# A change to a kernel

A Trainium2 kernel in Tile for eight cores. Each change is traced through the code before it is run; then its result is given, and at the end why.

## The inputs

From the reference program:

~~~python
kernel_name = 'mk_metaformer_d1_conv_nchw512_r4_e4b340'
~~~

The reference program's inputs, by name, type and shape, before any split over the cores:

~~~text
x: bfloat16 [16, 128, 32, 32]
L0_conv_Wq: bfloat16 [8, 128, 16]
L0_conv_Wk: bfloat16 [8, 128, 16]
L0_conv_Wv: bfloat16 [8, 128, 16]
L0_conv_Wproj: bfloat16 [128, 128]
L0_conv_bproj: bfloat16 [128]
L0_ffn_w_gating: bfloat16 [128, 16]
L0_ffn_w1: bfloat16 [16, 128, 512]
L0_ffn_w2: bfloat16 [16, 512, 128]
~~~

## The kernel

This version passes the check below.

~~~python
import numpy as np
import concourse.bass as bass
from concourse import mybir
F32 = mybir.dt.float32
BF = mybir.dt.bfloat16
U32 = mybir.dt.uint32
ALU = mybir.AluOpType
ACTF = mybir.ActivationFunctionType
AX = mybir.AxisListType
def input_shard_spec():
    return {"x": (("core_a", "core_b", "hbm"), None, None, None)}
def _consts():
    import ml_dtypes
    k = np.arange(128)
    ident = np.eye(128)
    upper = (k[:, None] < k[None, :]).astype(np.float32)
    ones = np.ones((128, 128))
    sel = (k[:, None] == 32 * (k[None, :] // 32) + 16).astype(np.float32)
    iota = np.tile(np.arange(256)[None, :], (128, 1))
    cb = np.concatenate([ident, upper, ones, sel, iota], axis=1).astype(ml_dtypes.bfloat16)
    ebase = np.tile(256.0 * np.arange(16)[None, :], (128, 1))
    kb = (k % 32 == 16).astype(np.float32)[:, None]
    mhalf = np.full((128, 8), -0.5)
    cf = np.concatenate([ebase, kb, mhalf], axis=1).astype(np.float32)
    return cb, cf
def kernel(tc, ins, outs):
    nc = tc.nc
    out = outs[0]
    x = ins["x"]
    cbn, cfn = _consts()
    cb_d = nc.inline_tensor(cbn, name="cbn")
    cf_d = nc.inline_tensor(cfn, name="cfn")
    from contextlib import ExitStack
    with ExitStack() as es:
        cp = es.enter_context(tc.sbuf_pool(name="const", bufs=1))
        bp = es.enter_context(tc.sbuf_pool(name="batch", bufs=2))
        pp = es.enter_context(tc.sbuf_pool(name="pexp", bufs=3))
        wp = es.enter_context(tc.sbuf_pool(name="work", bufs=2))
        dp = es.enter_context(tc.tile_pool(name="dram", bufs=1, space=bass.MemoryType.DRAM))
        psS = es.enter_context(tc.psum_pool(name="psS", bufs=2))
        psO = es.enter_context(tc.psum_pool(name="psO", bufs=2))
        psM = es.enter_context(tc.psum_pool(name="psM", bufs=2))
        X = [bp.tile([128, 1024], BF, name="X") for _ in range(2)]
        cb = cp.tile([128, 768], BF, name="cb")
        cf = cp.tile([128, 25], F32, name="cf")
        wst = cp.tile([128, 3, 8, 16], BF, name="wst")
        wqk = cp.tile([128, 2, 8, 32], BF, name="wqk")
        wpr = cp.tile([128, 2, 128], BF, name="wpr")
        wgb = cp.tile([128, 16], BF, name="wgb")
        w1 = cp.tile([128, 16, 512], BF, name="w1")
        w2 = cp.tile([128, 16, 4, 128], BF, name="w2")
        wgf = cp.tile([128, 16], F32, name="wgf")
        zrow = cp.tile([128, 128], BF, name="zrow")
        wsum = cp.tile([128, 16], F32, name="wsum")
        nc.gpsimd.memset(wqk[:], 0.0)
        nc.gpsimd.memset(wpr[:], 0.0)
        nc.gpsimd.memset(zrow[:], 0.0)
        for hh in range(2):
            nc.sync.dma_start(out=X[0][:, hh * 512:(hh + 1) * 512], in_=x[0].rearrange("c h w -> c (h w)")[:, hh * 512:(hh + 1) * 512])
        nc.scalar.dma_start(out=cb[:], in_=cb_d[:])
        for i, n in enumerate(("L0_conv_Wq", "L0_conv_Wk", "L0_conv_Wv")):
            (nc.scalar, nc.sync, nc.sync)[i].dma_start(out=wst[:, i], in_=ins[n].rearrange("h c d -> c h d"))
        nc.scalar.dma_start(out=cf[:], in_=cf_d[:])
        nc.sync.dma_start(out=X[1][:], in_=x[1].rearrange("c h w -> c (h w)"))
        nc.sync.dma_start(out=wgb[:], in_=ins["L0_ffn_w_gating"][:, :])
        for hg in range(2):
            for h in range(4):
                r = (hg * 4 + h) * 16
                nc.sync.dma_start(out=wpr[32 * h:32 * h + 16, hg, :], in_=ins["L0_conv_Wproj"][r:r + 16, :])
        nc.sync.dma_start(out=wpr[16:17, 0, :], in_=ins["L0_conv_bproj"][None, :])
        ident, upper, ones, sel, iota = (cb[:, 0:128], cb[:, 128:256], cb[:, 256:384], cb[:, 384:512], cb[:, 512:768])
        ebase, kb, mhalf = cf[:, 0:16], cf[:, 16:17], cf[:, 17:25]
        nc.gpsimd.tensor_copy(wqk[:, :, :, 0:16], wst[:, 0:2])
        nc.gpsimd.tensor_copy(wgf[:], wgb[:])
        nc.scalar.preload_act_table_set("natural_log_exp_and_others")
        def late_loads(after):
            for hh in range(2):
                d = nc.sync.dma_start(out=w1[:, hh * 8:hh * 8 + 8], in_=ins["L0_ffn_w1"][hh * 8:hh * 8 + 8].rearrange("e d h -> d e h"))
                tc.add_manual_dep(d.ins, after.ins.name, mybir.DependencyInfo(mybir.DependencyClass.Sync, mybir.DependencyReason.DATA), reason="late")
            for hh in range(2):
                d = nc.sync.dma_start(out=w2[:, hh * 8:hh * 8 + 8], in_=ins["L0_ffn_w2"][hh * 8:hh * 8 + 8].rearrange("e (p t) d -> p e t d", t=4))
                tc.add_manual_dep(d.ins, after.ins.name, mybir.DependencyInfo(mybir.DependencyClass.Sync, mybir.DependencyReason.DATA), reason="late")
        vaug = []
        for b in range(2):
            va = bp.tile([128, 8, 8, 32], BF, name="vaug")
            (nc.vector if b == 0 else nc.gpsimd).memset(va[:, :, :, 16:32], 1.0)
            vaug.append(va)
        def mtile(shape, dt, name="m"):
            return psM.tile(shape, dt, name="m")
        qT, kT, XT = [None, None], [None, None], [None, None]
        def rstd_of(mv, n, eps, name, use_act):
            ve = wp.tile([128, n], F32, name=name + "v")
            nc.vector.tensor_scalar(out=ve[:], in0=mv[:, :, 1], scalar1=eps, scalar2=None, op0=ALU.add)
            rs = wp.tile([128, n], F32, name=name + "r")
            if use_act:
                nc.scalar.activation(out=rs[:], in_=ve[:], func=ACTF.Ln)
                nc.scalar.activation(out=rs[:], in_=rs[:], func=ACTF.Exp, scale=-0.5)
            else:
                nc.gpsimd.tensor_tensor(out=rs[:], in0=ve[:], in1=mhalf[:, 0:n], op=ALU.pow)
            return rs
        def prologue(b):
            def pt(dt, name):
                t = psS.tile([128, 2, 512], F32, name="s")
                return t
            tp = mtile([128, 1024], BF)
            for j in range(8):
                nc.tensor.transpose(tp[:, j * 128:(j + 1) * 128], X[b][:, j * 128:(j + 1) * 128], ident)
            XT[b] = bp.tile([128, 8, 128], BF, name="XT")
            nc.vector.tensor_copy(XT[b][:].rearrange("p j c -> p (j c)"), tp[:])
            st = wp.tile([128, 8, 6], F32, name="st")
            mv = wp.tile([128, 8, 2], F32, name="mv")
            for j in range(8):
                nc.vector.bn_stats(out=st[:, j, :], in_=XT[b][:, j, :])
                nc.vector.bn_aggr(out=mv[:, j, :], in_=st[:, j, :])
            rs = rstd_of(mv, 8, 1e-6, "p", b == 0)
            xs = bp.tile([128, 8, 128], BF, name="xs")
            for j in range(8):
                nc.vector.tensor_scalar(out=xs[:, j, :], in0=XT[b][:, j, :], scalar1=mv[:, j, 0:1], scalar2=rs[:, j:j + 1], op0=ALU.subtract, op1=ALU.mult)
            xsf = xs[:].rearrange("p j c -> p (j c)")
            qT[b] = bp.tile([128, 2, 1024], BF, name="qT")
            kT[b] = bp.tile([128, 2, 1024], BF, name="kT")
            for hg in range(2):
                for which in range(2):
                    for c in range(2):
                        ps = mtile([128, 512], F32)
                        nc.tensor.matmul(ps[:], lhsT=wqk[:, which, hg * 4:hg * 4 + 4, :].rearrange("p h d -> p (h d)"), rhs=xsf[:, c * 512:(c + 1) * 512], start=True, stop=True)
                        if which == 0:
                            nc.vector.tensor_scalar(out=qT[b][:, hg, c * 512:(c + 1) * 512], in0=ps[:], scalar1=0.25, scalar2=None, op0=ALU.mult)
                        else:
                            nc.vector.tensor_scalar(out=kT[b][:, hg, c * 512:(c + 1) * 512], in0=ps[:], scalar1=kb, scalar2=None, op0=ALU.add)
            for jj in range(2):
                ps = mtile([128, 4, 8, 16], F32)
                for j in range(4):
                    nc.tensor.matmul(ps[:, j].rearrange("p h d -> p (h d)"), lhsT=xs[:, jj * 4 + j, :], rhs=wst[:, 2].rearrange("p h d -> p (h d)"), start=True, stop=True)
                nc.vector.tensor_copy(vaug[b][:, jj * 4:jj * 4 + 4, :, 0:16], ps[:])
        On = {}
        x1T, x1c, tn, lg, mv2, rs2 = {}, {}, {}, {}, {}, {}
        def norm_o(b, tcn, hg, ops):
            osb = wp.tile([128, 512], BF, name="osb")
            nc.vector.tensor_copy(osb[:], ops[:])
            den = mtile([128, 512], F32)
            nc.tensor.matmul(den[:], lhsT=sel, rhs=osb[:], start=True, stop=True)
            o = wp.tile([128, 512], BF, name="On%d" % hg)
            rc = wp.tile([128, 512], F32, name="rc")
            nc.vector.reciprocal(rc[:], den[:])
            nc.vector.tensor_tensor(out=o[:], in0=osb[:], in1=rc[:], op=ALU.mult)
            On[b, tcn, hg] = o
        def post(b, tcn):
            if tcn == 0:
                x1T[b] = bp.tile([128, 8, 128], F32, name="x1T")
                x1c[b] = bp.tile([128, 1024], F32, name="x1c")
                tn[b] = bp.tile([128, 8, 128], BF, name="tn")
                lg[b] = bp.tile([128, 8, 16], F32, name="lg")
                mv2[b] = bp.tile([128, 8, 2], F32, name="mv2")
                rs2[b] = bp.tile([128, 8], F32, name="rs2")
            o = [On[b, tcn, 0], On[b, tcn, 1]]
            j0 = tcn * 4
            pa = mtile([128, 512], F32)
            for hg in range(2):
                nc.tensor.matmul(pa[:], lhsT=wpr[:, hg, :], rhs=o[hg][:], start=(hg == 0), stop=(hg == 1))
            nc.vector.tensor_tensor(out=x1T[b][:, j0:j0 + 4, :].rearrange("p j c -> p (j c)"), in0=pa[:], in1=XT[b][:, j0:j0 + 4, :].rearrange("p j c -> p (j c)"), op=ALU.add)
            pb = mtile([128, 4, 128], F32)
            for j in range(4):
                for hg in range(2):
                    nc.tensor.matmul(pb[:, j, :], lhsT=o[hg][:, j * 128:(j + 1) * 128], rhs=wpr[:, hg, :], start=(hg == 0), stop=(hg == 1))
            nc.vector.tensor_tensor(out=x1c[b][:, tcn * 512:(tcn + 1) * 512], in0=pb[:].rearrange("p j c -> p (j c)"), in1=X[b][:, tcn * 512:(tcn + 1) * 512], op=ALU.add)
            st = wp.tile([128, 4, 6], F32, name="st2")
            for j in range(4):
                nc.vector.bn_stats(out=st[:, j, :], in_=x1T[b][:, j0 + j, :])
                nc.vector.bn_aggr(out=mv2[b][:, j0 + j, :], in_=st[:, j, :])
            ve = wp.tile([128, 4], F32, name="ve2")
            nc.vector.tensor_scalar(out=ve[:], in0=mv2[b][:, j0:j0 + 4, 1], scalar1=1e-5, scalar2=None, op0=ALU.add)
            nc.gpsimd.tensor_tensor(out=rs2[b][:, j0:j0 + 4], in0=ve[:], in1=mhalf[:, 0:4], op=ALU.pow)
            for j in range(j0, j0 + 4):
                nc.vector.tensor_scalar(out=tn[b][:, j, :], in0=x1T[b][:, j, :], scalar1=mv2[b][:, j, 0:1], scalar2=rs2[b][:, j:j + 1], op0=ALU.subtract, op1=ALU.mult)
            pl = mtile([128, 4, 16], F32)
            for j in range(4):
                nc.tensor.matmul(pl[:, j, :], lhsT=x1c[b][:, (j0 + j) * 128:(j0 + j + 1) * 128], rhs=wgf[:], start=True, stop=True)
            nc.vector.tensor_copy(lg[b][:, j0:j0 + 4, :], pl[:])
        def bc(ap, shape):
            return ap.unsqueeze(2).to_broadcast(shape)
        def moe(b):
            S3 = [128, 8, 16]
            v = nc.vector
            mean = mv2[b][:, :, 0]
            t0 = wp.tile(S3, F32, name="g0")
            v.tensor_tensor(out=t0[:], in0=wsum[:].unsqueeze(1).to_broadcast(S3), in1=bc(mean, S3), op=ALU.mult)
            l2 = wp.tile(S3, F32, name="g1")
            v.tensor_tensor(out=l2[:], in0=lg[b][:], in1=t0[:], op=ALU.subtract)
            m1 = wp.tile([128, 8], F32, name="m1")
            v.tensor_reduce(out=m1[:], in_=l2[:], axis=AX.X, op=ALU.max)
            d = wp.tile(S3, F32, name="gd")
            v.tensor_tensor(out=d[:], in0=l2[:], in1=bc(m1[:], S3), op=ALU.subtract)
            mk = wp.tile([128, 8, 2, 16], BF, name="mk")
            v.tensor_scalar(out=mk[:, :, 0, :], in0=d[:], scalar1=0.0, scalar2=None, op0=ALU.is_ge)
            d2 = wp.tile(S3, F32, name="gd2")
            v.scalar_tensor_tensor(out=d2[:], in0=mk[:, :, 0, :], scalar=-1e30, in1=d[:], op0=ALU.mult, op1=ALU.add)
            m2 = wp.tile([128, 8], F32, name="m2")
            v.tensor_reduce(out=m2[:], in_=d2[:], axis=AX.X, op=ALU.max)
            v.tensor_tensor(out=mk[:, :, 1, :], in0=d2[:], in1=bc(m2[:], S3), op=ALU.is_ge)
            dr = wp.tile(S3, F32, name="gdr")
            v.tensor_tensor(out=dr[:], in0=d[:], in1=bc(rs2[b][:], S3), op=ALU.mult)
            ee = wp.tile(S3, F32, name="gee")
            nc.scalar.activation(out=ee[:], in_=dr[:], func=ACTF.Exp)
            m2r = wp.tile([128, 8], F32, name="m2r")
            v.tensor_tensor(out=m2r[:], in0=m2[:], in1=rs2[b][:], op=ALU.mult)
            e2 = wp.tile([128, 8], F32, name="e2")
            nc.scalar.activation(out=e2[:], in_=m2r[:], func=ACTF.Exp)
            z = wp.tile([128, 8], F32, name="z")
            v.tensor_reduce(out=z[:], in_=ee[:], axis=AX.X, op=ALU.add)
            dn = wp.tile([128, 8], F32, name="dn")
            v.scalar_tensor_tensor(out=dn[:], in0=z[:], scalar=1e-9, in1=e2[:], op0=ALU.mult, op1=ALU.add)
            v.tensor_scalar(out=dn[:], in0=dn[:], scalar1=1.0, scalar2=None, op0=ALU.add)
            gg = wp.tile([128, 2, 8], F32, name="gg")
            v.reciprocal(gg[:, 0, :], dn[:])
            v.tensor_tensor(out=gg[:, 1, :], in0=gg[:, 0, :], in1=e2[:], op=ALU.mult)
            pos = mtile([128, 9, 32], F32)
            v8 = mk[:].rearrange("p j k e -> p j (k e)")
            nc.tensor.matmul(pos[:, 0:8, :], lhsT=upper, rhs=v8, start=True, stop=False, skip_group_check=True)
            for j in range(7):
                n = 7 - j
                nc.tensor.matmul(pos[:, j + 1:8, :], lhsT=ones, rhs=v8[:, j, :].unsqueeze(1).to_broadcast([128, n, 32]), start=False, stop=(j == 6), skip_group_check=True)
            for j in range(8):
                nc.tensor.matmul(pos[:, 8, :], lhsT=ones, rhs=v8[:, j, :], start=False, stop=(j == 7), skip_group_check=True)
            pv = wp.tile([128, 9, 2, 16], F32, name="pv")
            v.tensor_copy(pv[:].rearrange("p j k e -> p j (k e)"), pos[:])
            cnt = wp.tile([128, 16], F32, name="cnt")
            v.tensor_scalar(out=cnt[:], in0=pv[:, 8, 0, :], scalar1=256.0, scalar2=None, op0=ALU.min)
            v.tensor_tensor(out=pv[:, 0:8, 1, :], in0=pv[:, 0:8, 1, :], in1=cnt[:].unsqueeze(1).to_broadcast(S3), op=ALU.add)
            pm = wp.tile([128, 2, 8, 16], F32, name="pm")
            for k in range(2):
                v.scalar_tensor_tensor(out=pm[:, k], in0=pv[:, 0:8, k, :], scalar=1.0, in1=mk[:, :, k, :], op0=ALU.add, op1=ALU.mult)
            pc = wp.tile(S3, F32, name="pc")
            v.tensor_tensor(out=pc[:], in0=pm[:, 0], in1=pm[:, 1], op=ALU.add)
            v.tensor_scalar(out=pc[:], in0=pc[:], scalar1=-1.0, scalar2=None, op0=ALU.add)
            gt = wp.tile([128, 2, 8, 16], F32, name="gt")
            for k in range(2):
                v.tensor_tensor(out=gt[:, k], in0=mk[:, :, k, :], in1=bc(gg[:, k, :], S3), op=ALU.mult)
            gs = wp.tile(S3, F32, name="gs")
            v.tensor_tensor(out=gs[:], in0=gt[:, 0], in1=gt[:, 1], op=ALU.add)
            ixf = wp.tile([128, 2, 8], F32, name="ixf")
            for k in range(2):
                q = wp.tile(S3, F32, name="ixa")
                v.tensor_scalar(out=q[:], in0=pv[:, 0:8, k, :], scalar1=255.5, scalar2=1e6, op0=ALU.is_ge, op1=ALU.mult)
                v.tensor_tensor(out=q[:], in0=q[:], in1=pv[:, 0:8, k, :], op=ALU.add)
                v.tensor_tensor(out=q[:], in0=q[:], in1=ebase.unsqueeze(1).to_broadcast(S3), op=ALU.add)
                v.tensor_tensor(out=q[:], in0=q[:], in1=mk[:, :, k, :], op=ALU.mult)
                v.tensor_reduce(out=ixf[:, k, :], in_=q[:], axis=AX.X, op=ALU.add)
            ix = wp.tile([128, 2, 8], U32, name="ix")
            v.tensor_scalar(out=ix[:], in0=ixf[:], scalar1=4096.0, scalar2=None, op0=ALU.min)
            yield
            eo_d = dp.tile([4224, 128], BF, name="eo%d" % b)
            nc.gpsimd.dma_start(out=eo_d[4096:4224, :], in_=zrow[:])
            xg = bp.tile([128, 16, 256], BF, name="xg")
            for ep in range(8):
                C = wp.tile([128, 8, 2, 256], BF, name="C")
                for j in range(8):
                    for i in range(2):
                        e = ep * 2 + i
                        v.tensor_scalar(out=C[:, j, i, :], in0=iota, scalar1=pc[:, j, e:e + 1], scalar2=gs[:, j, e:e + 1], op0=ALU.is_equal, op1=ALU.mult)
                    if j % 2 == 1:
                        yield
                ps = mtile([128, 512], F32)
                for j in range(8):
                    nc.tensor.matmul(ps[:], lhsT=tn[b][:, j, :], rhs=C[:, j].rearrange("p i c -> p (i c)"), start=(j == 0), stop=(j == 7))
                v.tensor_copy(xg[:, 2 * ep:2 * ep + 2, :].rearrange("p i c -> p (i c)"), ps[:])
                yield
                for i in range(2):
                    e = ep * 2 + i
                    hT = wp.tile([128, 4, 256], BF, name="hT")
                    for hh in range(2):
                        ph = mtile([128, 2, 256], F32)
                        for q in range(2):
                            h = hh * 2 + q
                            nc.tensor.matmul(ph[:, q, :], lhsT=w1[:, e].rearrange("p (c t) -> p t c", t=4)[:, h, :], rhs=xg[:, e, :], start=True, stop=True)
                        v.tensor_scalar(out=hT[:, 2 * hh:2 * hh + 2, :], in0=ph[:], scalar1=0.0, scalar2=None, op0=ALU.max)
                        yield
                    po = mtile([128, 2, 128], F32)
                    for s in range(2):
                        for h in range(4):
                            nc.tensor.matmul(po[:, s, :], lhsT=hT[:, h, s * 128:(s + 1) * 128], rhs=w2[:, e, h, :], start=(h == 0), stop=(h == 3))
                    eo = wp.tile([128, 2, 128], BF, name="eo")
                    v.tensor_copy(eo[:], po[:])
                    nc.sync.dma_start(out=eo_d[e * 256:(e + 1) * 256, :].rearrange("(s p) d -> p s d", p=128), in_=eo[:])
                    yield
            G = bp.tile([128, 8, 2, 128], BF, name="G")
            for j in range(8):
                for k in range(2):
                    nc.gpsimd.indirect_dma_start(out=G[:, j, k, :], out_offset=None, in_=eo_d[:], in_offset=bass.IndirectOffsetOnAxis(ap=ix[:, k, j:j + 1], axis=0))
                yield
            fin = bp.tile([128, 1024], BF, name="fin")
            for c in range(2):
                pf = mtile([128, 4, 128], F32)
                for j in range(4):
                    for k in range(2):
                        nc.tensor.matmul(pf[:, j, :], lhsT=G[:, c * 4 + j, k, :], rhs=ident, start=(k == 0), stop=(k == 1))
                v.tensor_tensor(out=fin[:, c * 512:(c + 1) * 512], in0=pf[:].rearrange("p j c -> p (j c)"), in1=x1c[b][:, c * 512:(c + 1) * 512], op=ALU.add)
                yield
            every = cp.tile([128, 8, 1024], BF, name="every")
            with tc.collective(replica_groups=[list(range(8))], shared_outs=[every[:]], sems=1) as cc:
                (recv,) = cc.sems
                cc.remote_dma_broadcast_einops(every[:], fin[:], remote_sem=recv, repeat="R p f -> S p R f")
                cc.wait_inc(recv, 16, acquire=[every[:]])
            nc.sync.dma_start(out=out.rearrange("(r b) c h w -> b c r (h w)", b=2)[b], in_=every[:])
            yield
        prologue(0)
        ws = mtile([128, 16], F32)
        onesf = cp.tile([128, 128], F32, name="onesf")
        nc.gpsimd.memset(onesf[:], 1.0)
        nc.tensor.matmul(ws[:], lhsT=onesf[:], rhs=wgf[:], start=True, stop=True)
        nc.vector.tensor_copy(wsum[:], ws[:])
        blocks = [(b, t, hg, s, h) for b in range(2) for t in range(2) for hg in range(2) for s in range(8) for h in range(4)]
        groups = [blocks[i:i + 2] for i in range(0, len(blocks), 2)]
        P = {}
        O = {}
        def emit_S(g):
            ps = psS.tile([128, 2, 512], F32, name="s")
            for i, (b, t, hg, s, h) in enumerate(groups[g]):
                nc.tensor.matmul(ps[:, i, :], lhsT=kT[b][32 * h:32 * h + 32, hg, s * 128:(s + 1) * 128], rhs=qT[b][32 * h:32 * h + 32, hg, t * 512:(t + 1) * 512], start=True, stop=True)
            n = len(groups[g])
            p = pp.tile([128, 2, 512], BF, name="P")
            a = nc.scalar.activation(out=p[:, 0:n, :], in_=ps[:, 0:n, :], func=ACTF.Exp)
            if g == 4:
                late_loads(a)
            P[g] = p
        def emit_AV(g):
            p = P.pop(g)
            for i, (b, t, hg, s, h) in enumerate(groups[g]):
                if s == 0 and h == 0:
                    O[b, t, hg] = psO.tile([128, 512], F32, name="o")
                o = O[b, t, hg]
                nc.tensor.matmul(o[32 * h:32 * h + 32, :], lhsT=vaug[b][:, s, hg * 4 + h, :], rhs=p[:, i, :], start=(s == 0), stop=(s == 7))
                if s == 7 and h == 3:
                    norm_o(b, t, hg, O.pop((b, t, hg)))
                    if hg == 1:
                        post(b, t)
        filler = iter(())
        ng = len(groups)
        emit_S(0)
        emit_S(1)
        for g in range(ng):
            if g + 2 < ng:
                emit_S(g + 2)
            emit_AV(g)
            if g == 6:
                prologue(1)
            if g == 66:
                filler = moe(0)
            for _ in range(2):
                next(filler, None)
        for _ in filler:
            pass
        for _ in moe(1):
            pass
~~~

## The check

Each version is built for the chip and then run in the instruction-level simulator with its race detector on. The run must end, and the outputs must be finite and agree with the reference within bounds. A version can fail by a data race, a semaphore race, a deadlock, NaN or inf, wrong values, a read of memory that it has not written, or a refusal by the build. The simulator fills memory that was never written with NaN and refuses most reads of bytes that still belong to an earlier tile. Tile gives a tile its slot at its first write; tiles of one tag take their slots in the order in which the code first writes them, while other ready work may be reordered; a deadlock over slots is found when the kernel is built.

## Change 1, to the kernel above

~~~diff
--- before.py
+++ after.py
@@ -37,9 +37,9 @@
         pp = es.enter_context(tc.sbuf_pool(name="pexp", bufs=3))
         wp = es.enter_context(tc.sbuf_pool(name="work", bufs=2))
         dp = es.enter_context(tc.tile_pool(name="dram", bufs=1, space=bass.MemoryType.DRAM))
-        psS = es.enter_context(tc.psum_pool(name="psS", bufs=2))
-        psO = es.enter_context(tc.psum_pool(name="psO", bufs=2))
-        psM = es.enter_context(tc.psum_pool(name="psM", bufs=2))
+        psS = es.enter_context(tc.psum_pool(name="psS", bufs=3))
+        psO = es.enter_context(tc.psum_pool(name="psO", bufs=1))
+        psM = es.enter_context(tc.psum_pool(name="psM", bufs=1))
         X = [bp.tile([128, 1024], BF, name="X") for _ in range(2)]
         cb = cp.tile([128, 768], BF, name="cb")
         cf = cp.tile([128, 25], F32, name="cf")
@@ -50,11 +50,9 @@
         w1 = cp.tile([128, 16, 512], BF, name="w1")
         w2 = cp.tile([128, 16, 4, 128], BF, name="w2")
         wgf = cp.tile([128, 16], F32, name="wgf")
-        zrow = cp.tile([128, 128], BF, name="zrow")
         wsum = cp.tile([128, 16], F32, name="wsum")
         nc.gpsimd.memset(wqk[:], 0.0)
         nc.gpsimd.memset(wpr[:], 0.0)
-        nc.gpsimd.memset(zrow[:], 0.0)
         for hh in range(2):
             nc.sync.dma_start(out=X[0][:, hh * 512:(hh + 1) * 512], in_=x[0].rearrange("c h w -> c (h w)")[:, hh * 512:(hh + 1) * 512])
         nc.scalar.dma_start(out=cb[:], in_=cb_d[:])
@@ -85,8 +83,20 @@
             va = bp.tile([128, 8, 8, 32], BF, name="vaug")
             (nc.vector if b == 0 else nc.gpsimd).memset(va[:, :, :, 16:32], 1.0)
             vaug.append(va)
-        def mtile(shape, dt, name="m"):
-            return psM.tile(shape, dt, name="m")
+        wide = [True]
+        def mtile(shape, dt):
+            if wide[0]:
+                n = 1
+                for v in shape[1:]:
+                    n *= v
+                t = psS.tile([128, 2048 if dt == BF else 1024], dt, name="s")
+                ap = t[:, 0:n]
+                if len(shape) == 3:
+                    ap = ap.rearrange("p (a b) -> p a b", a=shape[1])
+                elif len(shape) == 4:
+                    ap = ap.rearrange("p (a b c) -> p a b c", a=shape[1], b=shape[2])
+                return ap
+            return psM.tile(shape, dt, name="m")[:]
         qT, kT, XT = [None, None], [None, None], [None, None]
         def rstd_of(mv, n, eps, name, use_act):
             ve = wp.tile([128, n], F32, name=name + "v")
@@ -99,14 +109,14 @@
                 nc.gpsimd.tensor_tensor(out=rs[:], in0=ve[:], in1=mhalf[:, 0:n], op=ALU.pow)
             return rs
         def prologue(b):
-            def pt(dt, name):
-                t = psS.tile([128, 2, 512], F32, name="s")
-                return t
             tp = mtile([128, 1024], BF)
             for j in range(8):
                 nc.tensor.transpose(tp[:, j * 128:(j + 1) * 128], X[b][:, j * 128:(j + 1) * 128], ident)
+                if j == 3:
+                    yield
             XT[b] = bp.tile([128, 8, 128], BF, name="XT")
             nc.vector.tensor_copy(XT[b][:].rearrange("p j c -> p (j c)"), tp[:])
+            yield
             st = wp.tile([128, 8, 6], F32, name="st")
             mv = wp.tile([128, 8, 2], F32, name="mv")
             for j in range(8):
@@ -128,16 +138,16 @@
                             nc.vector.tensor_scalar(out=qT[b][:, hg, c * 512:(c + 1) * 512], in0=ps[:], scalar1=0.25, scalar2=None, op0=ALU.mult)
                         else:
                             nc.vector.tensor_scalar(out=kT[b][:, hg, c * 512:(c + 1) * 512], in0=ps[:], scalar1=kb, scalar2=None, op0=ALU.add)
+                        yield
             for jj in range(2):
                 ps = mtile([128, 4, 8, 16], F32)
                 for j in range(4):
                     nc.tensor.matmul(ps[:, j].rearrange("p h d -> p (h d)"), lhsT=xs[:, jj * 4 + j, :], rhs=wst[:, 2].rearrange("p h d -> p (h d)"), start=True, stop=True)
                 nc.vector.tensor_copy(vaug[b][:, jj * 4:jj * 4 + 4, :, 0:16], ps[:])
+                yield
         On = {}
         x1T, x1c, tn, lg, mv2, rs2 = {}, {}, {}, {}, {}, {}
-        def norm_o(b, tcn, hg, ops):
-            osb = wp.tile([128, 512], BF, name="osb")
-            nc.vector.tensor_copy(osb[:], ops[:])
+        def norm_o(b, tcn, hg, osb):
             den = mtile([128, 512], F32)
             nc.tensor.matmul(den[:], lhsT=sel, rhs=osb[:], start=True, stop=True)
             o = wp.tile([128, 512], BF, name="On%d" % hg)
@@ -145,6 +155,7 @@
             nc.vector.reciprocal(rc[:], den[:])
             nc.vector.tensor_tensor(out=o[:], in0=osb[:], in1=rc[:], op=ALU.mult)
             On[b, tcn, hg] = o
+            yield
         def post(b, tcn):
             if tcn == 0:
                 x1T[b] = bp.tile([128, 8, 128], F32, name="x1T")
@@ -159,11 +170,15 @@
             for hg in range(2):
                 nc.tensor.matmul(pa[:], lhsT=wpr[:, hg, :], rhs=o[hg][:], start=(hg == 0), stop=(hg == 1))
             nc.vector.tensor_tensor(out=x1T[b][:, j0:j0 + 4, :].rearrange("p j c -> p (j c)"), in0=pa[:], in1=XT[b][:, j0:j0 + 4, :].rearrange("p j c -> p (j c)"), op=ALU.add)
+            yield
             pb = mtile([128, 4, 128], F32)
             for j in range(4):
                 for hg in range(2):
                     nc.tensor.matmul(pb[:, j, :], lhsT=o[hg][:, j * 128:(j + 1) * 128], rhs=wpr[:, hg, :], start=(hg == 0), stop=(hg == 1))
+                if j == 1:
+                    yield
             nc.vector.tensor_tensor(out=x1c[b][:, tcn * 512:(tcn + 1) * 512], in0=pb[:].rearrange("p j c -> p (j c)"), in1=X[b][:, tcn * 512:(tcn + 1) * 512], op=ALU.add)
+            yield
             st = wp.tile([128, 4, 6], F32, name="st2")
             for j in range(4):
                 nc.vector.bn_stats(out=st[:, j, :], in_=x1T[b][:, j0 + j, :])
@@ -175,8 +190,11 @@
                 nc.vector.tensor_scalar(out=tn[b][:, j, :], in0=x1T[b][:, j, :], scalar1=mv2[b][:, j, 0:1], scalar2=rs2[b][:, j:j + 1], op0=ALU.subtract, op1=ALU.mult)
             pl = mtile([128, 4, 16], F32)
             for j in range(4):
+                if j == 2:
+                    yield
                 nc.tensor.matmul(pl[:, j, :], lhsT=x1c[b][:, (j0 + j) * 128:(j0 + j + 1) * 128], rhs=wgf[:], start=True, stop=True)
             nc.vector.tensor_copy(lg[b][:, j0:j0 + 4, :], pl[:])
+            yield
         def bc(ap, shape):
             return ap.unsqueeze(2).to_broadcast(shape)
         def moe(b):
@@ -249,22 +267,43 @@
             ix = wp.tile([128, 2, 8], U32, name="ix")
             v.tensor_scalar(out=ix[:], in0=ixf[:], scalar1=4096.0, scalar2=None, op0=ALU.min)
             yield
-            eo_d = dp.tile([4224, 128], BF, name="eo%d" % b)
-            nc.gpsimd.dma_start(out=eo_d[4096:4224, :], in_=zrow[:])
+            eo_d = eo_ds[b]
             xg = bp.tile([128, 16, 256], BF, name="xg")
+            if b == 0:
+                xi_d = xi_ds[b]
+                scs = []
+                for k in range(2):
+                    for j in range(8):
+                        tg = wp.tile([128, 128], BF, name="tg", bufs=4)
+                        v.tensor_scalar(out=tg[:], in0=tn[b][:, j, :], scalar1=gg[:, k, j:j + 1], scalar2=None, op0=ALU.mult)
+                        d = nc.gpsimd.indirect_dma_start(out=xi_d[0:4096, :], out_offset=bass.IndirectOffsetOnAxis(ap=ix[:, k, j:j + 1], axis=0), in_=tg[:], in_offset=None, bounds_check=4095, oob_is_err=False)
+                        for q in scs:
+                            tc.declare_no_dep(d.ins, q.ins, reason="scatters write distinct rows")
+                        scs.append(d)
+                    yield
             for ep in range(8):
-                C = wp.tile([128, 8, 2, 256], BF, name="C")
-                for j in range(8):
-                    for i in range(2):
-                        e = ep * 2 + i
-                        v.tensor_scalar(out=C[:, j, i, :], in0=iota, scalar1=pc[:, j, e:e + 1], scalar2=gs[:, j, e:e + 1], op0=ALU.is_equal, op1=ALU.mult)
-                    if j % 2 == 1:
-                        yield
-                ps = mtile([128, 512], F32)
-                for j in range(8):
-                    nc.tensor.matmul(ps[:], lhsT=tn[b][:, j, :], rhs=C[:, j].rearrange("p i c -> p (i c)"), start=(j == 0), stop=(j == 7))
-                v.tensor_copy(xg[:, 2 * ep:2 * ep + 2, :].rearrange("p i c -> p (i c)"), ps[:])
-                yield
+                if b == 0:
+                    xr = wp.tile([128, 2, 2, 128], BF, name="xr", bufs=3)
+                    d = nc.sync.dma_start(out=xr[:].rearrange("p e s d -> p (e s) d"), in_=xi_d[ep * 512:(ep + 1) * 512, :].rearrange("(q p) d -> p q d", p=128))
+                    for q in scs:
+                        tc.add_manual_dep(d.ins, q.ins.name, mybir.DependencyInfo(mybir.DependencyClass.Sync, mybir.DependencyReason.DATA), reason="scattered rows")
+                    ps = mtile([128, 512], BF)
+                    for q in range(4):
+                        nc.tensor.transpose(ps[:, q * 128:(q + 1) * 128], xr[:, q // 2, q % 2, :], ident)
+                    v.tensor_copy(xg[:, 2 * ep:2 * ep + 2, :].rearrange("p i c -> p (i c)"), ps[:])
+                    yield
+                else:
+                    C = wp.tile([128, 8, 2, 256], BF, name="C")
+                    for j in range(8):
+                        for i in range(2):
+                            e = ep * 2 + i
+                            v.tensor_scalar(out=C[:, j, i, :], in0=iota, scalar1=pc[:, j, e:e + 1], scalar2=gs[:, j, e:e + 1], op0=ALU.is_equal, op1=ALU.mult)
+                    ps = mtile([128, 512], F32)
+                    for j in range(8):
+                        nc.tensor.matmul(ps[:], lhsT=tn[b][:, j, :], rhs=C[:, j].rearrange("p i c -> p (i c)"), start=(j == 0), stop=(j == 7))
+                    nc.scalar.activation(out=xg[:, 2 * ep:2 * ep + 2, :].rearrange("p i c -> p (i c)"), in_=ps[:], func=ACTF.Copy)
+                    yield
+            for ep in range(8):
                 for i in range(2):
                     e = ep * 2 + i
                     hT = wp.tile([128, 4, 256], BF, name="hT")
@@ -273,15 +312,20 @@
                         for q in range(2):
                             h = hh * 2 + q
                             nc.tensor.matmul(ph[:, q, :], lhsT=w1[:, e].rearrange("p (c t) -> p t c", t=4)[:, h, :], rhs=xg[:, e, :], start=True, stop=True)
-                        v.tensor_scalar(out=hT[:, 2 * hh:2 * hh + 2, :], in0=ph[:], scalar1=0.0, scalar2=None, op0=ALU.max)
+                        if b == 1 and hh == 0:
+                            nc.scalar.activation(out=hT[:, 2 * hh:2 * hh + 2, :], in_=ph[:], func=ACTF.Relu)
+                        else:
+                            v.tensor_scalar(out=hT[:, 2 * hh:2 * hh + 2, :], in0=ph[:], scalar1=0.0, scalar2=None, op0=ALU.max)
                         yield
-                    po = mtile([128, 2, 128], F32)
-                    for s in range(2):
+                    if i == 0:
+                        po = mtile([128, 4, 128], F32)
+                    for q in range(2):
                         for h in range(4):
-                            nc.tensor.matmul(po[:, s, :], lhsT=hT[:, h, s * 128:(s + 1) * 128], rhs=w2[:, e, h, :], start=(h == 0), stop=(h == 3))
-                    eo = wp.tile([128, 2, 128], BF, name="eo")
-                    v.tensor_copy(eo[:], po[:])
-                    nc.sync.dma_start(out=eo_d[e * 256:(e + 1) * 256, :].rearrange("(s p) d -> p s d", p=128), in_=eo[:])
+                            nc.tensor.matmul(po[:, 2 * i + q, :], lhsT=hT[:, h, q * 128:(q + 1) * 128], rhs=w2[:, e, h, :], start=(h == 0), stop=(h == 3))
+                    if i == 1:
+                        eo = wp.tile([128, 4, 128], BF, name="eo")
+                        v.tensor_copy(eo[:], po[:])
+                        nc.sync.dma_start(out=eo_d[ep * 512:(ep + 1) * 512, :].rearrange("(q p) d -> p q d", p=128), in_=eo[:])
                     yield
             G = bp.tile([128, 8, 2, 128], BF, name="G")
             for j in range(8):
@@ -303,8 +347,18 @@
                 cc.wait_inc(recv, 16, acquire=[every[:]])
             nc.sync.dma_start(out=out.rearrange("(r b) c h w -> b c r (h w)", b=2)[b], in_=every[:])
             yield
-        prologue(0)
+        for _ in prologue(0):
+            pass
         ws = mtile([128, 16], F32)
+        zbig = pp.tile([128, 16, 128], BF, name="zbig", bufs=1)
+        nc.gpsimd.memset(zbig[:], 0.0)
+        xi_ds, eo_ds = {}, {}
+        for b in range(2):
+            eo_ds[b] = dp.tile([4224, 128], BF, name="eo%d" % b)
+            nc.sync.dma_start(out=eo_ds[b][4096:4224, :], in_=zbig[:, 0, :])
+        xi_ds[0] = dp.tile([4096, 128], BF, name="xi0")
+        for q in range(2):
+            nc.sync.dma_start(out=xi_ds[0][q * 2048:(q + 1) * 2048, :].rearrange("(q p) d -> p q d", p=128), in_=zbig[:])
         onesf = cp.tile([128, 128], F32, name="onesf")
         nc.gpsimd.memset(onesf[:], 1.0)
         nc.tensor.matmul(ws[:], lhsT=onesf[:], rhs=wgf[:], start=True, stop=True)
@@ -331,24 +385,45 @@
                 o = O[b, t, hg]
                 nc.tensor.matmul(o[32 * h:32 * h + 32, :], lhsT=vaug[b][:, s, hg * 4 + h, :], rhs=p[:, i, :], start=(s == 0), stop=(s == 7))
                 if s == 7 and h == 3:
-                    norm_o(b, t, hg, O.pop((b, t, hg)))
+                    osb = wp.tile([128, 512], BF, name="osb")
+                    nc.vector.tensor_copy(osb[:], O.pop((b, t, hg))[:])
+                    front.append(norm_o(b, t, hg, osb))
                     if hg == 1:
-                        post(b, t)
-        filler = iter(())
+                        front.append(post(b, t))
+        from collections import deque
+        front, back = deque(), deque()
+        back.append(prologue(1))
+        def step():
+            for dq in (front, back):
+                while dq:
+                    try:
+                        next(dq[0])
+                        return
+                    except StopIteration:
+                        dq.popleft()
         ng = len(groups)
-        emit_S(0)
-        emit_S(1)
-        for g in range(ng):
-            if g + 2 < ng:
-                emit_S(g + 2)
-            emit_AV(g)
-            if g == 6:
-                prologue(1)
-            if g == 66:
-                filler = moe(0)
-            for _ in range(2):
-                next(filler, None)
-        for _ in filler:
-            pass
+        wide[0] = False
+        with tc.manual_schedule(engines={mybir.EngineType.PE}):
+            emit_S(0)
+            emit_S(1)
+            emit_S(2)
+            for g in range(0, ng, 2):
+                if g > 0:
+                    emit_S(g + 2) if g + 2 < ng else None
+                if g + 3 < ng:
+                    emit_S(g + 3)
+                if g > 0:
+                    emit_AV(g - 1)
+                emit_AV(g)
+                step()
+                step()
+                if g == 66:
+                    back.append(moe(0))
+            emit_AV(ng - 1)
+        wide[0] = True
+        while front:
+            step()
         for _ in moe(1):
             pass
+        while back:
+            step()
~~~

### Trace

1. Hunks in the diff's order.
   - Pools: psS goes to 3 slots, psO to 1, psM to 1. `zrow` is removed.
   - `mtile`: with `wide[0]` it takes a 4 KiB psS tile of tag "s" and returns a view. Otherwise it takes psM tag "m".
   - `prologue`, `norm_o` and `post` become generators with yields, some of them between matmuls of one PSUM tile. The copy to `osb` moves to `emit_AV`.
   - `moe`: `eo_d` comes from `eo_ds`. For b == 0, 16 scatters go into `xi_d`, with reads back into `xr` and transposes. For b == 1 the C path stays, evacuated by ScalarE. `po` becomes [128, 4, 128], filled over two experts.
   - After `prologue(0)`: `zbig`, the DRAM tiles and the zero writes.
   - Main loop: `front` and `back` deques, `step()`, PE under `manual_schedule`, `wide` switched to False and later back to True.

2. PSUM space. A psS tile is 2 × 512 × 4 = 4096 bytes, 2 banks, and 3 slots make 6. psO takes 1 and psM takes 1. The total is 8 of the 8 banks. The wide BF shape is 2048 × 2 = 4096 bytes, the same size. No view of `t[:, 0:n]` puts a single matmul across a bank: the widest fp32 outputs are 512 columns, and the bf16 `tp` ends at 2048 bytes. `pos` is 288 columns. Space and banks close.

3. SBUF space, in bytes per partition.
   - const: 53764 (w1, w2 and `every` at 16384 each, the rest small).
   - batch: 43616 × 2 = 87232.
   - work: 25584 × 2 = 51168, plus `tg` 4 × 256 = 1024 and `xr` 3 × 1024 = 3072, giving 55264.
   - pexp: 6144 + 4096 for `zbig` = 10240.
   - The sum is 206500. The Trainium skill's SBUF page gives about 208 KiB usable, 212992 bytes. The margin is about 6.3 KiB, so it fits apart from unusual padding.

4. Who writes the new DRAM bytes? `xi_ds[0]` rows 0..4095 are zeroed by two DMAs of 2048 rows, and `eo_ds[b]` rows 4096..4223 come from `zbig[:, 0, :]`. `zbig` is memset before those DMAs. Scatter indices equal to 4096 exceed `bounds_check=4095` and are dropped. The scatters go to distinct rows: a slot number is unique per expert, and the second choice is offset by `cnt`. `declare_no_dep` therefore removes only orders between disjoint rows, and each `xr` read carries a Sync dependency on all 16 scatters. The scattered row is gated `tn`, as `C` gave. This part closes on data.

5. Can `front` preempt a half-filled psM tile of `back`? `prologue(1)` yields after j == 3 with `tp` open. It has 1 + 1 + 8 + 2 = 12 yields, and two steps run per trip starting at g = 0, so its body is done at g = 12. The first `norm_o` is appended by `emit_AV(15)` at g = 16. Nothing is in `front` earlier, so `prologue(1)` is never interrupted.

6. psO with one slot: group 16 opens the next `O` in `emit_AV(16)`, after `emit_AV(15)` has issued the copy to `osb`. That copy needs the four finished accumulations of eight matmuls each, so PE waits for VectorE and proceeds. This closes. psS in the loop: S tiles run 3 ahead, and S(g+2) needs the slot of S(g-1), whose Exp has only the earlier S matmuls and a P slot before it. The P slot for g+2 is that of P(g-1), which is read by AV(g-1).

7. That last order deserves numbers. At g = 2 the written order is S(4), S(5), AV(1), AV(2). P has 3 slots. P(4) takes the slot of P(1), freed by AV(1), and P(5) takes the slot of P(2), freed by AV(2). On PE, S(4) needs the psS slot of S(1), freed by Exp(1). S(5) needs the slot of S(2), freed by Exp(2), whose P(2) has its own slot. Neither S waits on an Exp that waits on a later AV: Exp(4) waits on AV(1), which is behind S(5) on PE, and S(5) does not need Exp(4). At g = 0 only S(3) follows the first three, and it needs Exp(0). Later, S(6) needs Exp(3), which needs P(0) freed by AV(0), earlier on PE. It closes.

8. When does `moe(0)` run, and with which pool? At g = 64 `emit_AV(63)` appends `norm_o` and `post(0, 1)`, with 1 + 5 yields. Their six steps fill g = 64, 66 and 68. `moe(0)` is appended at g = 66, after that trip's steps, so its first `next` is at g = 70. `wide[0]` is False there, so every `mtile` call takes psM tag "m", one slot. Inside `manual_schedule` PE keeps the written order.

9. Counting the yields of `moe(0)`: 1 after routing, 2 for the scatters, 8 for the `xr` transposes, 2 for the first `ph` pair. The 14th call reaches `if i == 0: po = mtile([128, 4, 128], F32)`. From g = 70 on, 10 steps pass by g = 78. At g = 80 `emit_AV(79)` appends one `norm_o`, which takes one step. The remaining step is the 11th, and g = 82 gives the 12th and 13th. The 14th and 15th fall at g = 84, well inside the loop, which ends at g = 126.

10. Does the single slot hold there? At i == 0, `po` is first written in `po[:, 2 * i + q, :]`, columns of q = 0, 1, so `po` now owns the psM slot. The read that ends `po` is `v.tensor_copy(eo[:], po[:])`, guarded by `if i == 1`. The 15th call, i = 1, hh = 0, runs `ph = mtile([128, 2, 256], F32)` with tag "m" again, and its matmul needs that slot.

11. Following the cycle: the `ph` matmul for e = 1 waits for the release of `po`. That release follows the copy to `eo`. The copy needs the i == 1 matmuls into `po[:, 2..3, :]`, and these read `hT` of e = 1, computed from that very `ph`. They also stand behind `ph` on PE. No reordering of another engine breaks it, because the chain is pure data plus the slot. In the earlier code `po` was copied out within the same expert, before the next `ph`.

12. Would the same code pass elsewhere? In `moe(1)` `wide[0]` is True, so psS offers three slots: `po` keeps one and the `ph` tiles rotate through the others. Only the narrow run of `moe(0)` is affected. `post` keeps `pb` or `pl` open across a yield too, but nothing ahead of it in `front` can take "m" in between, as the deque serves its head first.

13. Forecast. The space sums, zeroed rows and scatter orders hold as far as traced. The circular wait between `po` and the second expert's `ph` in the one-slot psM pool is certain on every schedule and is found while the kernel is built, before any data could go wrong. A deadlock is expected.

Verdict before the run: it deadlocks (chance of passing: 3 in 100).

### Result

The version deadlocked.

~~~text
concourse.bass_interp.DeadlockException: Deadlock detected!
Tile m_1314 (needed by I-1315, InstMatmult from kernel.py::314) is waiting for a slot of tag 'm' (without tag= or offset=, a tile's tag is its name) of pool 'psM' (bufs=1); all of that tag's slots are held by m_1304.
If the tiles on a line above must be live at the same time, raise bufs= for their tag or give some of them another tag.
Core 0, ins I-1316, InstMatmult from kernel.py::314 deadlocked waiting for instruction I-1315, InstMatmult from kernel.py::314 to start in instruction I-1316
Core 0, ins I-1317, InstTensorScalarPtr from kernel.py::318 deadlocked waiting for instruction I-1316, InstMatmult from kernel.py::314 to complete in instruction I-1317
Core 0, ins I-1317, InstTensorScalarPtr from kernel.py::318 deadlocked waiting for instruction I-1315, InstMatmult from kernel.py::314 to complete in instruction I-1317
Core 0, ins I-1319, InstMatmult from kernel.py::373 deadlocked waiting for instruction I-1316, InstMatmult from kernel.py::314 to start in instruction I-1319
Core 0, ins I-1320, InstMatmult from kernel.py::373 deadlocked waiting for instruction I-1319, InstMatmult from kernel.py::373 to start in instruction I-1320
Core 0, ins I-1322, InstActivation from kernel.py::376 deadlocked waiting for instruction I-1319, InstMatmult from kernel.py::373 to complete in instruction I-1322
Core 0, ins I-1322, InstActivation from kernel.py::376 deadlocked waiting for instruction I-1320, InstMatmult from kernel.py::373 to complete in instruction I-1322
Core 0, ins I-1324, InstMatmult from kernel.py::373 deadlocked waiting for instruction I-1320, InstMatmult from kernel.py::373 to start in instruction I-1324
Core 0, ins I-1325, InstMatmult from kernel.py::373 deadlocked waiting for instruction I-1319,
~~~

## Trying a fix

Step 11 found this fault. The message's `m_1304`, holding the only `m` slot of `psM` (bufs=1), is `po`; `m_1314`, needed by I-1315 at line 314, is the second expert's `ph`. The repair tried here ends `po` within each expert, while `eo` and its store can stay paired.

~~~diff
--- before.py
+++ after.py
@@ -318,12 +318,12 @@
                             v.tensor_scalar(out=hT[:, 2 * hh:2 * hh + 2, :], in0=ph[:], scalar1=0.0, scalar2=None, op0=ALU.max)
                         yield
-                    if i == 0:
-                        po = mtile([128, 4, 128], F32)
+                    po = mtile([128, 2, 128], F32)
                     for q in range(2):
                         for h in range(4):
-                            nc.tensor.matmul(po[:, 2 * i + q, :], lhsT=hT[:, h, q * 128:(q + 1) * 128], rhs=w2[:, e, h, :], start=(h == 0), stop=(h == 3))
+                            nc.tensor.matmul(po[:, q, :], lhsT=hT[:, h, q * 128:(q + 1) * 128], rhs=w2[:, e, h, :], start=(h == 0), stop=(h == 3))
+                    if i == 0:
+                        eo = wp.tile([128, 4, 128], BF, name="eo")
+                    v.tensor_copy(eo[:, 2 * i:2 * i + 2, :], po[:])
                     if i == 1:
-                        eo = wp.tile([128, 4, 128], BF, name="eo")
-                        v.tensor_copy(eo[:], po[:])
                         nc.sync.dma_start(out=eo_d[ep * 512:(ep + 1) * 512, :].rearrange("(q p) d -> p q d", p=128), in_=eo[:])
                     yield
~~~

Each `po` is copied out before its yield, so no narrow `moe(0)` tile stays open in `psM`. No space is added. After 51 steps `moe(0)` pauses in expert 13 with one `eo` and one `hT` half written; each tag has a second slot, which `moe(1)` can reuse alone. The scatters under `declare_no_dep` have not yet been judged by the race detector, and they are the main remaining risk. Chance of passing: 70 in 100.

The patched version passed the check.

The run confirms that reading out `po` within each expert removes the deadlock, and that the scatters and the half-written `eo` and `hT` across `moe(1)` pass together; no run tested those alone, and the patched version was not run on a chip. The patch cures the fault and declares no new dependency by hand. It gives up the single copy of four column blocks, now two. Lending `psM` a bank would instead cost `psS` its third slot.

## Why change 1 failed

The message names the slot that is missing and the tile that holds it. The rule behind it is that a tile needs a free slot of its tag, and a slot is free only after the last use of the tile that holds it. Before the change `psM` had two slots, and `po` was also copied out within its own expert, before the next `ph` was written. Either one would have prevented this wait.

On a chip. The build stops while the instructions are being ordered, so no program exists and nothing reaches a chip.

The trace in hindsight. Steps 9 to 11 decided it, and their counts hold: 1 + 2 + 8 + 2 yields, then calls 14 and 15 at g = 84.

One size in step 3 is false, and the sums built on it with it: "25584 × 2" is 25552 × 2, because `rstd_of` with "p" names its tile "pv", the tag that `moe` also uses. The total is then 206436, not "206500", and it still fits. Step 5's "g = 12" is one trip late for the body: the 12th call, which issues the last copy, falls at g = 10, and the next call at g = 12 only ends the generator. Its conclusion holds.

The patch leaves step 4's scatters, bounds and zero fill as they were, so its pass agrees with that step in this check. Step 12's claim that the two-expert `po` would pass with three psS slots was not run, since the patched version no longer has that form.

To carry over. When a pool loses slots or a tile is kept open for longer, count the tiles of its tag that are first written before its last use. If they can find no free slot while it is open, check whether that last use depends on one of them, through data or through an engine's fixed order. If it does, the build deadlocks.
